# Transformer layer with per-batch style modulation and top-2 expert routing

A Trainium2 kernel in raw Bass, and a series of changes to it. Each change is traced through the code, then its result is given.

Each engine runs its own instruction stream and is ordered against the others by counted semaphores only. `all_slots` walks 32 batches as a software pipeline: normalisation, attention scores built from split bf16 parts, softmax, feed-forward and routing work on different batches or pairs in one slot. Routed rows are scattered by indirect DMA into `rows_scr`, where every expert owns a region of `REGION` rows, and the vector engine then builds a table of expert and start row per 128-row tile. `all_tiles` walks these tiles, copying the expert's weights into `w_now`, a view of `score`, and scattering results to `y_scr`. A final loop adds both expert outputs of each token.

## The inputs

The reference program's inputs, by name, type and shape:

~~~text
x: float32 [32, 128, 128]
itok_B_34_63: int32 [32]
fside_Bx16xSxS_0: float32 [32, 16, 128, 128]
itok_B_6_14: int32 [32]
mask_Bx1xSxS_bk0: bool [32, 1, 128, 128]
L0_cond_W_ada: float32 [128, 256]
L0_cond_b_ada: float32 [256]
L0_cond_Wq: float32 [128, 128]
L0_cond_bq: float32 [128]
L0_cond_Wk: float32 [128, 128]
L0_cond_bk: float32 [128]
L0_cond_Wv: float32 [128, 128]
L0_cond_bv: float32 [128]
L0_cond_Wo: float32 [128, 128]
L0_cond_bo: float32 [128]
L0_cond_W1: float32 [128, 512]
L0_cond_b1: float32 [512]
L0_cond_W2: float32 [512, 128]
L0_cond_b2: float32 [128]
L0_cond_g2: float32 [128]
L0_cond_beta2: float32 [128]
L1_cond_ln_g: float32 [128]
L1_cond_ln_b: float32 [128]
L1_cond_subj_emb: float32 [32, 64]
L1_cond_hyp_w1: float32 [64, 128]
L1_cond_hyp_b1: float32 [128]
L1_cond_hyp_w2: float32 [128, 128]
L1_cond_hyp_b2: float32 [128]
L1_cond_sty_w1: float32 [128, 64]
L1_cond_sty_b1: float32 [64]
L1_cond_sty_w2: float32 [64, 256]
L1_cond_sty_b2: float32 [256]
L1_cond_router_w: float32 [128, 8]
L1_cond_exp_w1: float32 [8, 128, 512]
L1_cond_exp_b1: float32 [8, 512]
L1_cond_exp_w2: float32 [8, 512, 128]
L1_cond_exp_b2: float32 [8, 128]
~~~

## The kernel

This version passes the check below. Parts that the changes do not touch are left out, as marked.

~~~python
from contextlib import ExitStack
import numpy as np
import concourse.bass as bass
from concourse import mybir
ALU = mybir.AluOpType
ACT = mybir.ActivationFunctionType
AX = mybir.AxisListType
F32 = mybir.dt.float32
BF16 = mybir.dt.bfloat16
I32 = mybir.dt.int32
U32 = mybir.dt.uint32
U8 = mybir.dt.uint8
P = 128
NB = 32
H, HD = 16, 8
FF = 512
NCH = FF // P
E = 8
TOPK = 2
SLOTS = 8
Q_PART = [0, 0, 0, 1, 1, 1, 2, 2]
K_PART = [0, 1, 2, 0, 1, 2, 0, 1]
BK = 64 + NCH
VC = HD + 1
VW = 8 * VC
MASKED = -3.0e38
W_WIDTH = [2 * P, P, P, P, P, P, 64, 8]
W_AT = [sum(W_WIDTH[:k]) for k in range(len(W_WIDTH))]
W_COLS = sum(W_WIDTH)
ROW = 138
DEST, GATE = 136, 137
TOKENS = NB * P
REGION = TOKENS + P
MAX_TILES = TOPK * TOKENS // P + E - 1
TILES = -(-MAX_TILES // 4) * 4
NOWHERE = 4 * TOPK * TOKENS
EPS, EPS_T = 1e-5, 1e-8
# ... lines 38 to 40 left out
N_COLS = 15
class At:
    def __init__(self, unit, i, c, count=None):
        self.unit, self.i, self.c = unit, i, c
        self.count = count or (NB if unit == 4 else NB // 2)
    @property
    def v(self):
        return self.i * self.unit + self.c
    def ring(self, r):
        return self.c % r
    def turn(self, r):
        return self.i * (self.unit // r) + self.c // r
    def __bool__(self):
        return not isinstance(self.i, int) or 0 <= self.v < self.count
class Slot:
    def __init__(self, i, b):
        self.i, self.b, self.odd = i, b, b % 2 == 1
    def tile(self, lag):
        return At(4, self.i, self.b - lag, TILES)
    def batch(self, lag):
        return At(4, self.i, self.b - lag)
    def pair(self, ahead):
        return At(2, self.i, (self.b + ahead) // 2)
def wait(eng, sem, value):
    if not isinstance(value, int) or value > 0:
        eng.wait_ge(sem, value)
def wait_first(eng, *options):
    for exists, sem, value in options:
        if exists:
            wait(eng, sem, value)
            return
def settle(eng, n):
    if not isinstance(n.i, int):
        eng.nop(nofuse=True)
FIRST_SLOT, LOOP_FROM, LOOP_TO, LAST_SLOT = -4, 2, 6, 38
def all_slots(eng, slot, after=None):
    for s in range(FIRST_SLOT, 4 * LOOP_FROM):
        slot(Slot(s // 4, s % 4))
        if after and s in after:
            after[s]()
    with eng.Fori(LOOP_FROM, LOOP_TO) as i:
        for b in range(4):
            slot(Slot(i, b))
    for s in range(4 * LOOP_TO, LAST_SLOT + 1):
        slot(Slot(s // 4, s % 4))
def all_tiles(eng, slot):
    for s in range(0, 8):
        slot(Slot(s // 4, s % 4))
    with eng.Fori(2, TILES // 4) as i:
        for b in range(4):
            slot(Slot(i, b))
    for s in range(TILES, TILES + 4):
        slot(Slot(s // 4, s % 4))
def build(nc, a, out, phases=3):
    ctx = ExitStack()
    with ctx:
        def sb(name, shape, dt=F32):
            return ctx.enter_context(nc.sbuf_tensor(name, shape, dt))
        def sem(name):
            return ctx.enter_context(nc.semaphore(name))
        part_scr = nc.dram_tensor("part_scr", (2, 6, P, 2 * P), BF16, kind="Internal").ap()
        rows_scr = nc.dram_tensor("rows_scr", (E * REGION, ROW), F32, kind="Internal").ap()
        y_scr = nc.dram_tensor("y_scr", (TOPK * TOKENS + P, P), F32, kind="Internal").ap()
# ... lines 104 to 137 left out
        pad_i = sb("pad_i", [P, E], I32)
        base_e = sb("base_e", [P, E])
        run = sb("run", [P, 4, 4 + E])
        past = sb("past", [P, 3, E])
# ... lines 142 to 195 left out
        def res(n):
            return resid[:, bass.ds(n.v, 1), :].rearrange("p o d -> p (o d)")
        def bank(name):
            return ctx.enter_context(nc.psum_tensor(name, [P, 512], F32))
# ... lines 200 to 202 left out
        m0, m1, m2 = bank("m0"), bank("m1"), bank("m2")
        w_loaded, c_loaded, e_loaded = sem("w_loaded"), sem("c_loaded"), sem("e_loaded")
        const_ready = sem("const_ready")
        dve_const = sem("dve_const")
        pre_dve, pre_act, pre_pe, style_dve = sem("pre_dve"), sem("pre_act"), sem("pre_pe"), sem("style_dve")
        x_loaded = [sem(f"x_loaded{r}") for r in range(2)]
        mask_loaded = [sem(f"mask_loaded{r}") for r in range(2)]
        bias_loaded = [sem(f"bias_loaded{r}") for r in range(4)]
        parts_stored = sem("parts_stored")
        stack_loaded = [sem(f"stack_loaded{r}") for r in range(2)]
        (p_xt, p_xb, p_qk, p_v, p_s, p_t, p_pv, p_den, p_ct, p_wo, p_n2, p_up, p_dn, p_zt, p_rr, p_pos) = (
            sem(n) for n in ("p_xt", "p_xb", "p_qk", "p_v", "p_s", "p_t", "p_pv", "p_den", "p_ct", "p_wo", "p_n2",
                             "p_up", "p_dn", "p_zt", "p_rr", "p_pos"))
        (a_xt, a_qk, a_exp, a_c, a_ct, a_h2, a_tanh, a_ht, a_rr, a_gate, a_hf, a_mask,
         a_part) = (
            sem(n) for n in ("a_xt", "a_qk", "a_exp", "a_c", "a_ct", "a_h2", "a_tanh", "a_ht", "a_rr", "a_gate", "a_hf",
                             "a_mask", "a_part"))
        (v_statf, v_xn, v_xb, v_v, v_part, v_s, v_ctx, v_x2, v_n2, v_u, v_gelu, v_x3, v_z, v_statt,
         v_hf, v_route, v_pos) = (
            sem(n) for n in ("v_statf", "v_xn", "v_xb", "v_v", "v_part", "v_s", "v_ctx", "v_x2", "v_n2",
                             "v_u", "v_gelu", "v_x3", "v_z", "v_statt", "v_hf", "v_route", "v_pos"))
        v_gates = sem("v_gates")
        v_mv, v_posc, v_hf3, v_rt = sem("v_mv"), sem("v_posc"), sem("v_hf3"), sem("v_rt")
        (g_rf, g_r2, g_r3, g_rt, g_sub, g_b2) = (sem(n) for n in ("g_rf", "g_r2", "g_r3", "g_rt", "g_sub", "g_b2"))
        g_rows = [sem(f"g_rows{r}") for r in range(2)]
        z_rows, z_rows_sp, t_tab, mp_tab = sem("z_rows"), sem("z_rows_sp"), sem("t_tab"), sem("mp_tab")
        b1_ready = sem("b1_ready")
        B1_STEPS = 14
        TAB_STEPS = 15
        rows_loaded = [sem(f"rows_loaded{r}") for r in range(4)]
        (mp_t, mp_up, mp_dn, ma_ht, ma_relu, ma_y, mv_meta, mv_w, mv_y) = (
            sem(n) for n in ("mp_t", "mp_up", "mp_dn", "ma_ht", "ma_relu", "ma_y", "mv_meta", "mv_w", "mv_y"))
        y_out = [sem(f"y_out{r}") for r in range(4)]
        y_loaded = [sem(f"y_loaded{r}") for r in range(4)]
        summed, stored = sem("summed"), sem("stored")
        N_C, N_E, N_W = 3, 3 + E, 8
        PART = P * 2 * P
        w_now = [score[:, r].rearrange("p h t -> p (h t)")[:, 0:EXPERT] for r in range(4)]
        block = ctx.enter_context(nc.Block())
        @block.sync
        def _(sp):
            def load(dst, src, sem_):
                sp.dma_start(dst, src).then_inc(sem_, 16)
            load(ints[:], a["ints"].rearrange("(o k) b -> o k b", o=1).broadcast_to((P, 2, NB)), c_loaded)
            load(cols[:], a["cols"], c_loaded)
            load(x_in[:, 0], a["x"][0:2].rearrange("b t d -> t b d"), x_loaded[0])
            load(w_sq[:], a["w_sq"], c_loaded)
# ... lines 250 to 257 left out
            def load_x(j):
                wait(sp, v_xn, 2 * (j.v - 1))
                settle(sp, j)
                sp.dma_start(x_in[:, j.ring(2)], a["x"][bass.ds(j.v * 2, 2)].rearrange("b t d -> t b d")).then_inc(
                    x_loaded[j.ring(2)], 16)
            def load_mask(j):
                wait(sp, a_mask, j.v - 1)
                settle(sp, j)
                sp.dma_start(mask_u8[:, j.ring(2)], a["mask"][bass.ds(j.v * 2, 2)].rearrange("b q k -> q b k")).then_inc(
                    mask_loaded[j.ring(2)], 16)
            def load_bias(n):
                wait(sp, p_t, 4 * (n.v - 3))
                settle(sp, n)
                for h0 in (0, 8):
                    sp.dma_start(score[:, n.ring(4), h0:h0 + 8],
                                 a["bias"][bass.ds(n.v, 1), h0:h0 + 8].rearrange("o h q k -> q (o h) k")).then_inc(
                        bias_loaded[n.ring(4)], 16)
            def store_parts(j):
                if not isinstance(j.v, int) or j.v >= 2:
                    sp.wait_ge(stack_loaded[j.ring(2)], 16 * 12 * (j.turn(2)))
                settle(sp, j)
                sp.wait_ge(v_part, 4 * (j.v + 1))
                settle(sp, j)
                for half in range(2):
                    sp.dma_start(part_scr[j.ring(2), 3 * half:3 * half + 3].rearrange("a p t -> p a t"),
                                 qk_p[:, :, half, :]).then_inc(parts_stored, 16)
            def load_stack(j):
                r = j.ring(2)
                sp.wait_ge(parts_stored, 32 * (j.v + 1))
                settle(sp, j)
                wait(sp, p_s, 8 * (j.v - 1))
                settle(sp, j)
                base = r * 6 * PART
                for hh in range(2):
                    for s0, n_sl in ((0, 3), (3, 3), (6, 2)):
                        rows = slice(64 * hh + HD * s0, 64 * hh + HD * (s0 + n_sl))
                        q_src = bass.AP(tensor=part_scr.tensor, offset=base + Q_PART[s0] * PART + hh * 64 * 2 * P,
                                        ap=[[0, n_sl], [8 * 2 * P, HD], [1, 8 * 2 * P]])
                        k_src = bass.AP(tensor=part_scr.tensor, offset=base + 3 * PART + hh * 64 * 2 * P,
                                        ap=[[PART, n_sl], [8 * 2 * P, HD], [1, 8 * 2 * P]])
                        sp.dma_start(q_st[rows, r].rearrange("p a t -> p (a t)"), q_src).then_inc(stack_loaded[r], 16)
                        sp.dma_start(k_st[rows, r, hh].rearrange("p a t -> p (a t)"), k_src).then_inc(stack_loaded[r], 16)
            def load_experts():
                sp.dma_start(w_e[:, :, X_W1:X_W2], a["exp_w1"].rearrange("e p n -> p e n")).then_inc(e_loaded, 16)
                for e in range(E):
                    sp.dma_start(w_e[:, e, X_W2:X_B1].rearrange("p (c n) -> p c n", c=NCH),
                                 a["exp_w2"][e].rearrange("(c p) n -> p c n", p=P)).then_inc(e_loaded, 16)
                sp.dma_start(w_e[:, :, X_B1:X_B2], a["exp_b1"]).then_inc(e_loaded, 16)
                sp.dma_start(w_e[:, :, X_B2:EXPERT],
                             a["exp_b2"].rearrange("(o e) n -> o e n", o=1).broadcast_to((P, E, P))).then_inc(e_loaded, 16)
            def slot(s):
                if isinstance(s.i, int) and 4 * s.i + s.b == 2:
                    load_experts()
                if not s.odd and s.pair(8):
                    j = s.pair(8)
                    if not isinstance(j.v, int) or j.v >= 2:
                        load_x(j)
                if not s.odd:
                    if s.pair(2):
                        load_stack(s.pair(2))
                    if s.pair(2):
                        load_mask(s.pair(2))
                if s.batch(-2):
                    load_bias(s.batch(-2))
                if s.odd and s.pair(3):
                    store_parts(s.pair(3))
            all_slots(sp, slot)
            sp.wait_ge(t_tab, 2)
            for e in range(E // 2, E):
                first = sp.value_load(pad_i[0:1, e:e + 1], min_val=0, max_val=E * REGION - P)
                sp.dma_start(rows_scr[bass.ds(first, P), :], zero_row[:, :]).then_inc(z_rows_sp, 16)
            for r in range(2):
                sp.wait_ge(g_rows[r], 32 * NB // 2)
            sp.wait_ge(z_rows, 16 * E // 2)
            sp.wait_ge(z_rows_sp, 16 * E // 2)
            sp.wait_ge(t_tab, TAB_STEPS)
            def load_rows(n):
                wait(sp, mp_t, n.v - 3)
                settle(sp, n)
                wait(sp, mv_meta, n.v - 3)
                settle(sp, n)
                first = sp.value_load(tab[0:1, 1, bass.ds(n.v, 1)], min_val=0, max_val=E * REGION - P)
                sp.dma_start(rows_in[:, n.ring(4)], rows_scr[bass.ds(first, P), :]).then_inc(rows_loaded[n.ring(4)], 16)
            load_rows(At(4, 0, 0, TILES))
            load_rows(At(4, 0, 1, TILES))
            def tile_slot(s):
                if s.tile(-2):
                    load_rows(s.tile(-2))
# ... lines 346 to 359 left out
        def _(pool):
            def step(ins, n):
                ins.then_inc(const_ready, 1)
                pool.wait_ge(const_ready, n)
            step(nc.gpsimd.memset(ident[:], 0.0), 1)
            step(nc.gpsimd.affine_select(out=ident[:], in_=ident[:], compare_op=ALU.not_equal, fill=1.0, base=0,
# ... lines 366 to 377 left out
            step(nc.gpsimd.iota(count[:], pattern=[[REGION, E]], base=0, channel_multiplier=0,
                                allow_small_or_imprecise_dtypes=True), 10)
            step(nc.gpsimd.iota(base_e[:], pattern=[[-(REGION // P), E]], base=0, channel_multiplier=0,
                                allow_small_or_imprecise_dtypes=True), 11)
            step(nc.gpsimd.memset(run[:], 0.0), 12)
# ... lines 383 to 388 left out
            def sub(n, half):
                pool.wait_ge(v_s, 4 * n.v + 2 * half + 2)
                h0 = 8 * half
                sl = score[:, n.ring(4), h0:h0 + 8, :]
                nc.gpsimd.tensor_tensor(sl, sl, top[:, n.ring(2), h0:h0 + 8].unsqueeze(2).broadcast_to((P, 8, P)),
                                        ALU.subtract).then_inc(g_sub, 1)
            def slot(s):
# ... lines 396 to 411 left out
                if n:
# ... lines 413 to 415 left out
                    for k in range(TOPK):
                        nc.gpsimd.indirect_dma_start(
                            rows_scr[:, :], bass.IndirectOffsetOnAxis(ap=slot_i[:, n.ring(2), k:k + 1], axis=0),
                            row[:, n.ring(2), k, :], None).then_inc(g_rows[n.ring(2)], 16)
                if s.batch(0):
                    sub(s.batch(0), 0)
                n = s.batch(4)
                if n:
                    pool.wait_ge(v_statt, 3 * n.v + 3)
                    nc.gpsimd.tensor_tensor(rs_t[:, n.ring(2):n.ring(2) + 1], mv_t[:, n.ring(2), 1:2], m_half[:, 0:1],
                                            ALU.pow).then_inc(g_rt, 1)
                if not s.odd and s.pair(6):
                    j = s.pair(6)
                    pool.wait_ge(v_statf, 4 * j.v + 4)
                    nc.gpsimd.tensor_tensor(rs_f[:, j.ring(2)], mv_f[:, j.ring(2), :, 1], m_half[:, 0:2],
                                            ALU.pow).then_inc(g_rf, 1)
            for c in (0, ):
                j = At(2, 0, c)
                pool.wait_ge(v_statf, 4 * j.v + 4)
                nc.gpsimd.tensor_tensor(rs_f[:, j.ring(2)], mv_f[:, j.ring(2), :, 1], m_half[:, 0:2],
                                        ALU.pow).then_inc(g_rf, 1)
            all_slots(pool, slot)
            pool.wait_ge(t_tab, 2)
            for e in range(E // 2):
                nc.gpsimd.indirect_dma_start(rows_scr[:, :], bass.IndirectOffsetOnAxis(ap=pad_i[:, e:e + 1], axis=0),
                                             zero_row[:, :], None).then_inc(z_rows, 16)
            def tile_slot(s):
                n = s.tile(3)
                if n:
                    pool.wait_ge(ma_y, n.v + 1)
                    settle(pool, n)
                    nc.gpsimd.indirect_dma_start(
                        y_scr[:, :], bass.IndirectOffsetOnAxis(ap=dest_i[:, n.ring(4):n.ring(4) + 1], axis=0),
                        y_g[:, n.ring(4)], None, bounds_check=TOPK * TOKENS - 1,
                        oob_is_err=False).then_inc(y_out[n.ring(4)], 16)
            all_tiles(pool, tile_slot)
        @block.scalar
        def _(act):
            def once(ins):
                ins.then_inc(pre_act, 1)
# ... lines 456 to 461 left out
            def style_1():
                act.wait_ge(pre_pe, 4)
                once(nc.scalar.activation(pre[:, 7], t_ps[0][:, 0:NB], ACT.Relu, bias=cols[:, C_HB1:C_HB1 + 1]))
            def style_2():
                act.wait_ge(pre_pe, 5)
                once(nc.scalar.activation(pre[:, 8], t_ps[1][:, 0:NB], ACT.Identity, bias=cols[:, C_HB2:C_HB2 + 1]))
            def style_3():
                act.wait_ge(pre_pe, 6)
                once(nc.scalar.activation(pre[0:64, 9], c_ps[0:64, 0:NB], ACT.Relu, bias=cols[0:64, C_SB1:C_SB1 + 1]))
            def style_4():
                act.wait_ge(pre_pe, 8)
                once(nc.scalar.activation(beta[:], t_ps[1][:, 0:NB], ACT.Identity, bias=cols[:, C_SB2B:C_SB2B + 1]))
            def style_5():
                act.wait_ge(style_dve, 4)
                once(nc.scalar.activation(pre[:, 10], pre[:, 1], ACT.Exp))
                act.wait_ge(pre_act, 8)
                once(nc.scalar.activation(pre[:, 11], pre[:, 10], ACT.Ln, bias=1.0))
            def exps(n, c):
                act.wait_ge(p_t, 4 * n.v + c + 1)
                wait(act, p_pv, 4 * n.v + c - 1)
                nc.scalar.activation(prob[:, c % 2], t_ps[c % 2][:, :], ACT.Exp).then_inc(a_exp, 1)
            def slot(s):
# ... lines 484 to 489 left out
                if n:
                    act.wait_ge(p_rr, n.v + 1)
                    wait(act, g_rows[n.ring(2)], 32 * n.turn(2))
                    nc.scalar.activation(row[:, n.ring(2), :, 0:P + E],
                                         m0[:, 0:P + E].unsqueeze(1).broadcast_to((P, TOPK, P + E)),
                                         ACT.Copy).then_inc(a_rr, 1)
                p = s.batch(1)
                if p:
                    exps(p, 0)
                if not s.odd and s.pair(4):
                    j = s.pair(4)
                    act.wait_ge(p_xt, j.v + 1)
# ... lines 502 to 504 left out
                    for b in range(2):
                        nc.scalar.activation(x_t[:, j.ring(2), b * P:(b + 1) * P], m0[:, b * P:(b + 1) * P],
                                             ACT.Identity, bias=shift[:, bass.ds(j.v * 2 + b, 1)],
                                             scale=scale1[:, bass.ds(j.v * 2 + b, 1)]).then_inc(a_xt, 1)
                if s.odd and s.pair(3):
                    j = s.pair(3)
                    act.wait_ge(p_qk, j.v + 1)
# ... lines 512 to 564 left out
            all_slots(act, slot, {-3: style_1, -2: style_2, -1: style_3, 0: style_4, 1: style_5})
            act.wait_ge(t_tab, TAB_STEPS)
            def tile_slot(s):
                n = s.tile(0)
# ... lines 569 to 572 left out
                n = s.tile(1)
                if n:
                    act.wait_ge(mp_up, n.v + 1)
                    wait(act, mp_dn, n.v - 1)
                    for c in range(NCH):
                        ins = nc.scalar.activation(hid[:, n.ring(2), c], s_ps[n.ring(2)][:, c * P:(c + 1) * P], ACT.Relu,
                                                   bias=w_now[n.ring(4)][:, X_B1 + c:X_B1 + c + 1])
                    ins.then_inc(ma_relu, 1)
                n = s.tile(2)
                if n:
                    act.wait_ge(mv_y, n.v + 1)
                    wait(act, y_out[n.ring(4)], 16 * n.turn(4))
                    nc.scalar.activation(y_g[:, n.ring(4)], y_b[:, n.ring(2)], ACT.Copy,
# ... lines 586 to 588 left out
        def _(dve):
            seen = [0]
            def once(ins):
                ins.then_inc(pre_dve, 1)
                seen[0] += 1
                dve.wait_ge(pre_dve, seen[0])
            def stats_f(j, between=()):
# ... lines 596 to 607 left out
                wait(dve, g_rf, j.v - 1)
                nc.vector.tensor_scalar(mv_f[:, r, :, 1], mv_f[:, r, :, 1], EPS, None, ALU.add).then_inc(v_statf, 2)
            stats_f(At(2, 0, 0))
            dve.wait_ge(c_loaded, 16 * N_C)
            dve.wait_ge(const_ready, 10)
            once(nc.vector.tensor_copy(pre[:, 0], ints[:, 0]))
            once(nc.vector.tensor_scalar(pre[:, 0], pre[:, 0], 0.01, 4000.0, ALU.mult, ALU.mult))
# ... lines 615 to 627 left out
            nc.vector.tensor_scalar(pre[:, 2], cols[:, C_PHASE:C_PHASE + 1].broadcast_to((P, NB)), two_pi, None,
                                    ALU.mult).then_inc(dve_const, 1)
            dve.wait_ge(dve_const, 1)
            nc.vector.tensor_tensor(pre[:, 4], pre[:, 3], pre[:, 2], ALU.add).then_inc(dve_const, 1)
            dve.wait_ge(dve_const, 2)
            once(nc.vector.tensor_scalar(pre[:, 4], pre[:, 4], float(np.float32(3.1415925)),
                                         -float(np.float32(3.1415925)), ALU.min, ALU.max))
# ... lines 635 to 641 left out
            def style(ins):
                styled[0] += 1
                ins.then_inc(style_dve, 1)
                dve.wait_ge(style_dve, styled[0])
            def style_0():
                dve.wait_ge(pre_pe, 3)
                style(nc.vector.tensor_copy(pre[0:64, 3], c_ps[0:64, 0:NB]))
            def style_4():
                dve.wait_ge(pre_pe, 7)
                style(nc.vector.tensor_scalar(gamma[:, :, 0], t_ps[0][:, 0:NB], cols[:, C_SB2G:C_SB2G + 1], None,
                                              ALU.add))
                style(nc.vector.tensor_scalar(pre[:, 0], gamma[:, :, 0], -1.0, None, ALU.mult))
                style(nc.vector.tensor_tensor(pre[:, 1], pre[:, 0], gamma[:, :, 0], ALU.min))
            def style_5():
                dve.wait_ge(pre_act, 9)
                style(nc.vector.scalar_tensor_tensor(gamma[:, :, 0], gamma[:, :, 0], 0.0, pre[:, 11],
                                                     ALU.max, ALU.add))
                style(nc.vector.tensor_scalar(gamma[:, :, 0], gamma[:, :, 0], EPS_T, None, ALU.add))
                style(nc.vector.tensor_scalar(gamma[:, :, 1], gamma[:, :, 0], -1.0, None, ALU.mult))
            def norm_f(j):
                r = j.ring(2)
                dve.wait_ge(g_rf, j.v + 1)
                wait(dve, p_xt, j.v)
                for b in range(2):
                    nc.vector.tensor_scalar(x_n[:, b], x_in[:, r, b], mv_f[:, r, b, 0:1], rs_f[:, r, b:b + 1],
                                            ALU.subtract, ALU.mult).then_inc(v_xn, 1)
            def scores(n, c, *between):
                between = list(between) + [None] * (4 - len(between))
                if n:
                    if c == 0:
                        dve.wait_ge(bias_loaded[n.ring(4)], 32 * (n.turn(4) + 1))
                        wait(dve, g_sub, 2 * (n.v - 1))
                    dve.wait_ge(p_s, 4 * n.v + c + 1)
                    settle(dve, n)
                for k, step in enumerate(between):
                    if n:
                        h = 4 * c + k
                        ins = nc.vector.tensor_tensor_reduce(
                            score[:, n.ring(4), h, :], s_ps[c % 2][:, k * P:(k + 1) * P], score[:, n.ring(4), h, :],
                            1.0, -3.4e38, ALU.add, ALU.max, top[:, n.ring(2), h:h + 1])
                        if k == 3:
                            ins.then_inc(v_s, 1)
                    if step:
                        step()
            def stats(n, src, st, mv, eps, s_, k):
                if not n:
                    return ()
                def first():
                    if k == 4:
                        dve.wait_ge(s_, k * n.v + 1)
                        settle(dve, n)
                    nc.vector.bn_stats(st[:], src).then_inc(s_, 1)
                def second():
                    dve.wait_ge(s_, k * n.v + k - 2)
                    settle(dve, n)
                    nc.vector.bn_aggr(mv[:, n.ring(2)], st[:]).then_inc(s_, 1)
                def third():
                    dve.wait_ge(s_, k * n.v + k - 1)
                    nc.vector.tensor_scalar(mv[:, n.ring(2), 1:2], mv[:, n.ring(2), 1:2], eps, None,
                                            ALU.add).then_inc(s_, 1)
                return first, second, third
            norm_f(At(2, 0, 0))
            made = [0]
            def make(ins):
                made[0] += 1
                ins.then_inc(b1_ready, 1)
                dve.wait_ge(b1_ready, made[0])
# ... lines 709 to 721 left out
            def slot(s):
# ... lines 723 to 746 left out
                if n:
                    dve.wait_ge(a_gate, n.v + 1)
                    wait(dve, g_rows[n.ring(2)], 32 * n.turn(2))
                    for k in range(TOPK):
                        nc.vector.tensor_scalar(row[:, n.ring(2), k, GATE:GATE + 1], gate[:, 1:2], k - 0.5, 0.5,
# ... lines 752 to 764 left out
                    def pick_rows(n=n, hot_n=hot_n):
                        nc.vector.tensor_tensor(pick[:], hot_n, pos[:].unsqueeze(1).broadcast_to((P, TOPK, E)),
                                                ALU.mult).then_inc(v_posc, 1)
                    def sum_rows(n=n):
                        dve.wait_ge(v_posc, 5 * n.v + 2)
                        nc.vector.tensor_reduce(slot_f[:], pick[:], AX.X, ALU.add).then_inc(v_posc, 1)
                    def put_dest(n=n):
                        nc.vector.tensor_copy(row[:, n.ring(2), :, DEST],
                                              dest_tab[:, bass.ds(n.v, 1), :]).then_inc(v_posc, 2)
                    def put_rows(n=n):
                        dve.wait_ge(v_posc, 5 * n.v + 5)
                        nc.vector.tensor_copy(slot_i[:, n.ring(2)], slot_f[:]).then_inc(v_pos, 1)
                    scores(s.batch(0), 1, pick_rows, sum_rows, put_dest, put_rows)
                else:
                    scores(s.batch(0), 1)
                if not s.odd and s.pair(4):
                    j = s.pair(4)
                    dve.wait_ge(p_xb, j.v + 1)
                    nc.vector.tensor_tensor(resid[:, bass.ds(j.v * 2, 2), :],
                                            m0[:, 0:2 * P].rearrange("p (b d) -> p b d", b=2),
                                            bo_bc.unsqueeze(1).broadcast_to((P, 2, P)), ALU.add).then_inc(v_xb, 1)
                if s.odd and s.pair(1):
                    j = s.pair(1)
                    dve.wait_ge(p_v, j.v + 1)
# ... lines 789 to 819 left out
                    def find(n=n, lg=lg):
                        dve.wait_ge(v_rt, 4 * n.v + 1)
                        settle(dve, n)
                        nc.vector.max_index(ix8[:], top8[:], lg).then_inc(v_rt, 1)
                        wait(dve, a_gate, n.v)
                        nc.vector.tensor_tensor(gate[:, 0:1], top8[:, 1:2], top8[:, 0:1],
                                                ALU.subtract).then_inc(v_route, 2)
                    def to_float(n=n):
                        dve.wait_ge(v_rt, 4 * n.v + 2)
                        nc.vector.tensor_copy(ix_f[:], ix8[:, 0:TOPK]).then_inc(v_rt, 1)
                    def one_hot(n=n):
                        dve.wait_ge(v_rt, 4 * n.v + 3)
                        nc.vector.tensor_tensor(hot[:, n.ring(2)], ix_f[:].unsqueeze(2).broadcast_to((P, TOPK, E)),
                                                iota_e[:].unsqueeze(1).broadcast_to((P, TOPK, E)),
                                                ALU.is_equal).then_inc(v_rt, 1)
                    def both_hot(n=n):
                        dve.wait_ge(v_rt, 4 * n.v + 4)
                        wait(dve, p_pos, n.v)
                        nc.vector.tensor_tensor(hot_b[:], hot[:, n.ring(2), 0], hot[:, n.ring(2), 1],
                                                ALU.add).then_inc(v_route, 1)
# ... lines 840 to 843 left out
                if n:
                    dve.wait_ge(a_tanh, n.v + 1)
                    wait(dve, p_dn, n.v)
                    nc.vector.scalar_tensor_tensor(act_1[:], up_t[:], 1.0,
                                                   m2[:, :].rearrange("p (c t) -> p c t", c=NCH),
                                                   ALU.add, ALU.mult).then_inc(v_gelu, 1)
                if s.odd and s.pair(5):
                    norm_f(s.pair(5))
                if s.odd and s.pair(3):
                    j = s.pair(3)
                    dve.wait_ge(a_part, j.v + 1)
# ... lines 855 to 861 left out
                scores(s.batch(0), 3, *(stats(n, res(n), stat_2, mv_2, EPS, v_x2, 4) if n else ()))
                if s.odd and s.pair(3):
                    dve.wait_ge(v_part, 4 * j.v + 2)
                    nc.vector.tensor_copy(flat[1], qk_r[:]).then_inc(v_part, 1)
                    dve.wait_ge(v_part, 4 * j.v + 3)
                    nc.vector.tensor_tensor(flat[2], qk_r[:], flat[1], ALU.subtract).then_inc(v_part, 1)
                n = s.batch(4)
                if n:
                    dve.wait_ge(a_ht, n.v + 1)
                    settle(dve, n)
                chain = list(stats(n, h_t[:, n.ring(2)], stat_t, mv_t, EPS_T, v_statt, 3)) if n else []
                if chain:
                    chain.pop(0)()
                if not s.odd and s.pair(6):
                    stats_f(s.pair(6), chain)
                for step in chain:
                    step()
            def pad_values():
                dve.wait_ge(const_ready, 11)
                nc.vector.tensor_scalar(base_e[:], base_e[:], 0.5 - 0.5 / P, None, ALU.add).then_inc(dve_const, 1)
                nc.vector.memset(v_pad[:].rearrange("p r t h c -> p (r t h c)"), 0.0).then_inc(dve_const, 1)
                dve.wait_ge(dve_const, 4)
                for r in range(4):
                    for t in range(2):
                        nc.vector.memset(bass.AP(tensor=v_pad, offset=(r * 2 + t) * 8 * VW + HD,
                                                 ap=[[4 * 2 * 8 * VW, P], [VW + VC, 8], [1, 1]]), 1.0).then_inc(dve_const, 1)
            all_slots(dve, slot, {-4: lambda: (style_0(), pad_values()), -2: lambda: b1_part(0), -1: lambda: b1_part(1),
                                  0: style_4, 1: style_5, 2: lambda: b1_part(2)})
            steps = [0]
            def table(ins, n=1):
                steps[0] += n
                ins.then_inc(t_tab, n)
                dve.wait_ge(t_tab, steps[0])
            V = nc.vector
            dve.wait_ge(v_pos, 2 * NB)
            dve.wait_ge(const_ready, 12)
            table(V.tensor_scalar(pad_f[:], count[:], iota_p[:, 0:1], None, ALU.add))
            table(V.tensor_copy(pad_i[:], pad_f[:]))
            table(V.scalar_tensor_tensor(run[:, 0, 4:], count[:], 1.0 / P, base_e[:], ALU.mult, ALU.add))
            table(V.tensor_scalar(run[:, 0, 4:], run[:, 0, 4:], magic, magic, ALU.add, ALU.subtract))
            for k in range(3):
                table(V.tensor_tensor(run[:, k + 1, 4:], run[:, k, 4:], run[:, k, 4 - 2 ** k:4 + E - 2 ** k], ALU.add))
            table(V.tensor_scalar(past[:, 1], run[:, 0, 4:], -float(P), float(REGION), ALU.mult, ALU.add))
            table(V.tensor_scalar(past[:, 0, 0:E - 1], run[:, 3, 4:3 + E], iota_p[:, 0:1], None, ALU.is_le))
            table(V.tensor_reduce(tc[:, 0:1], past[:, 0, 0:E - 1], AX.X, ALU.add))
            table(V.tensor_tensor(past[:, 2, 0:E - 1], past[:, 0, 0:E - 1], past[:, 1, 0:E - 1], ALU.mult))
            table(V.tensor_reduce(tc[:, 1:2], past[:, 2, 0:E - 1], AX.X, ALU.add))
            table(V.scalar_tensor_tensor(tc[:, 2:3], iota_p[:], float(P), tc[:, 1:2], ALU.mult, ALU.add))
            table(V.tensor_tensor(tc[:, 3:4], tc[:, 2:3], count[:, E - 1:E], ALU.min))
            dve.wait_ge(mp_tab, 1)
            table(V.tensor_copy(tab[:], c_ps[0:1, 0:2 * P].rearrange("p (k t) -> p k t", k=2)))
            assert steps[0] == TAB_STEPS
            dve.wait_ge(e_loaded, 16 * N_E)
            def tile_slot(s):
                n = s.tile(0)
                if n:
                    r = n.ring(4)
                    e = dve.value_load(tab[0:1, 0, bass.ds(n.v, 1)], min_val=0, max_val=E - 1)
                    wait(dve, mv_y, n.v - 3)
                    nc.vector.tensor_copy(w_now[r], w_e[:, bass.ds(e, 1), :].rearrange("p o f -> p (o f)")).then_inc(mv_w, 1)
                n = s.tile(2)
                if n:
                    dve.wait_ge(mp_dn, n.v + 1)
                    wait(dve, ma_y, n.v - 1)
                    nc.vector.tensor_tensor(y_b[:, n.ring(2)], [m0, m1][n.ring(2)][:, 0:P],
                                            w_now[n.ring(4)][:, X_B2:EXPERT], ALU.add).then_inc(mv_y, 1)
                n = s.tile(0)
                if n:
                    r = n.ring(4)
                    dve.wait_ge(rows_loaded[r], 16 * (n.turn(4) + 1))
                    wait(dve, y_out[r], 16 * n.turn(4))
                    nc.vector.tensor_copy(dest_i[:, r:r + 1], rows_in[:, r, DEST:DEST + 1])
                    nc.vector.tensor_copy(gate_m[:, r:r + 1], rows_in[:, r, GATE:GATE + 1]).then_inc(mv_meta, 1)
            all_tiles(dve, tile_slot)
            for c in range(4):
                dve.wait_ge(y_loaded[c], 32)
                for k in range(TOPK):
# ... lines 939 to 942 left out
        def _(pe):
# ... lines 944 to 949 left out
            pe.wait_ge(pre_dve, 12)
            mm(c_ps[0:64, 0:NB], subj[:], pre[0:NB, 2], start=True, stop=True).then_inc(pre_pe, 1)
            def style_1():
                pe.wait_ge(style_dve, 1)
                mm(t_ps[0][:, 0:NB], hyp_w1, pre[0:64, 3], start=True, stop=True).then_inc(pre_pe, 1)
            def style_2():
                pe.wait_ge(pre_act, 4)
                mm(t_ps[1][:, 0:NB], hyp_w2, pre[:, 7], start=True, stop=True).then_inc(pre_pe, 1)
            def style_3():
                pe.wait_ge(pre_act, 5)
                mm(c_ps[0:64, 0:NB], sty_w1, pre[:, 8], start=True, stop=True).then_inc(pre_pe, 1)
                pe.wait_ge(const_ready, 18)
            def style_4():
                pe.wait_ge(pre_act, 6)
                mm(t_ps[0][:, 0:NB], sty_w2[:, 0:P], pre[0:64, 9], start=True, stop=True).then_inc(pre_pe, 1)
                mm(t_ps[1][:, 0:NB], sty_w2[:, P:2 * P], pre[0:64, 9], start=True, stop=True).then_inc(pre_pe, 1)
                pe.wait_ge(style_dve, 2)
                pe.wait_ge(pre_act, 7)
                pe.wait_ge(dve_const, 12)
            def scores(n, c):
                j_r, b = (n.c // 2) % 2, n.c % 2
                if c == 0:
                    pe.wait_ge(stack_loaded[j_r], 16 * 12 * (n.i + n.c // 4 + 1))
                    pe.wait_ge(a_mask, n.i * 2 + n.c // 2 + 1)
                wait(pe, v_s, 4 * n.v + c - 1)
                ps = s_ps[c % 2]
                mm(ps[:, :], ident_b[:], mask_b[:, j_r, b].unsqueeze(1).broadcast_to((P, 4, P)), start=True, stop=False,
                   skip_group_check=True)
                for k in range(2):
                    pr = 2 * c + k
                    ins = mm(ps[:, k * 2 * P:(k + 1) * 2 * P], q_st[:, j_r, pr, b * P:(b + 1) * P],
                             k_st[:, j_r, :, pr, b * P:(b + 1) * P], start=False, stop=True,
                             skip_group_check=True)
                ins.then_inc(p_s, 1)
            def turn(n, c):
                if c % 2 == 0:
                    pe.wait_ge(g_sub, 2 * n.v + c // 2 + 1)
                wait(pe, a_exp, 4 * n.v + c - 1)
                for k in range(4):
                    ins = pe.transpose(t_ps[c % 2][:, k * P:(k + 1) * P], score[:, n.ring(4), 4 * c + k, :], ident[:])
                ins.then_inc(p_t, 1)
            def values(n, c):
                if c == 0:
                    wait(pe, a_c, n.v)
                    pe.wait_ge(v_v, n.v + 1)
                pe.wait_ge(a_exp, 4 * n.v + c + 1)
                for k in range(4):
                    h = 4 * c + k
                    ins = mm(c_ps[0:VW, (h // 8) * P:(h // 8 + 1) * P], v_pad[:, n.ring(4), h // 8, h % 8, :],
                             prob[:, c % 2, k * P:(k + 1) * P], start=(h % 8 == 0), stop=(h % 8 == 7))
                ins.then_inc(p_pv, 1)
            def slot(s):
# ... lines 1002 to 1007 left out
                zt5 = (s.batch(5), a_ht, s.batch(5).v + 1)
                if not s.odd and s.pair(4):
                    j = s.pair(4)
                    pe.wait_ge(v_xn, 2 * j.v + 2)
# ... lines 1012 to 1014 left out
                    ins.then_inc(p_xt, 1)
                if s.odd and s.pair(3):
                    j = s.pair(3)
                    pe.wait_ge(a_xt, 2 * j.v + 2)
# ... lines 1019 to 1037 left out
                if p:
                    turn(p, 1)
                if not s.odd and s.pair(4):
                    j = s.pair(4)
                    pe.wait_ge(a_xt, 2 * j.v + 2)
                    for b in range(2):
                        ins = pe.transpose(m0[:, b * P:(b + 1) * P], x_t[:, j.ring(2), b * P:(b + 1) * P], ident[:])
                    ins.then_inc(p_xb, 1)
                if s.odd and s.pair(1):
                    j = s.pair(1)
                    wait_first(pe, (s.pair(3), a_qk, 2 * s.pair(3).v + 2), rr6, zt5)
# ... lines 1049 to 1071 left out
                if s.batch(4):
                    d = s.batch(4)
                    pe.wait_ge(v_z, d.v + 1)
                    wait_first(pe, (not s.odd and s.pair(4), v_xb, s.pair(4).v + 1),
                               (s.odd and s.pair(1), v_v, 2 * s.pair(1).v + 2), rr6, zt5)
                    pe.transpose(m0[:, 0:P], z_3[:], ident[:]).then_inc(p_zt, 1)
                if s.batch(2):
# ... lines 1079 to 1107 left out
            all_slots(pe, slot, {-3: style_1, -2: style_2, -1: style_3, 0: style_4,
                                 2: lambda: pe.wait_ge(b1_ready, B1_STEPS)})
            pe.wait_ge(t_tab, TAB_STEPS - 1)
            mm(c_ps[0:1, 0:P], tc[:, 0:1], ident[:], start=True, stop=True)
            mm(c_ps[0:1, P:2 * P], tc[:, 3:4], ident[:], start=True, stop=True).then_inc(mp_tab, 1)
            pe.wait_ge(t_tab, TAB_STEPS)
            pe.wait_ge(e_loaded, 16 * N_E)
            def tile_slot(s):
                n = s.tile(1)
# ... lines 1117 to 1124 left out
                n = s.tile(0)
# ... lines 1126 to 1129 left out
                n = s.tile(2)
                if n:
                    pe.wait_ge(ma_relu, n.v + 1)
                    wait(pe, mv_y, n.v - 1)
                    for c in range(NCH):
                        ins = mm([m0, m1][n.ring(2)][:, 0:P], hid[:, n.ring(2), c],
                                 w_now[n.ring(4)][:, X_W2 + c * P:X_W2 + (c + 1) * P],
                                 start=(c == 0), stop=(c == NCH - 1))
                    ins.then_inc(mp_dn, 1)
            all_tiles(pe, tile_slot)
def kernel(**inputs):
    import concourse.bacc as _bacc
    from concourse.bass_utils import run_bass_kernel_spmd as _run
    def heads_last(w):
        return w.reshape(w.shape[:-1] + (8, 2, HD)).transpose(*range(w.ndim - 1), w.ndim, w.ndim + 1, w.ndim - 1).reshape(
            w.shape)
# ... lines 1146 to 1172 left out
    a = {k[3:-5]: nc.dram_tensor(k, v.shape, mybir.dt.from_np(v.dtype), kind="ExternalInput").ap()
         for k, v in arrays.items()}
    out = nc.dram_tensor("out_0_dram", (NB, P, P), F32, kind="ExternalOutput").ap()
# ... lines 1176 to 1179 left out
~~~

## The check

Each version is built for the chip and then run in the instruction-level simulator with its race detector on. The run must end, and the outputs must be finite and agree with the reference within bounds. A version can fail by a data race (a PSUM bank conflict among them), a semaphore race, a deadlock, NaN or inf, wrong values, a read of memory that it has not written, or a refusal by the build. The simulator fills memory that was never written with NaN and refuses most reads of bytes that still belong to an earlier tile.

## Change 1, to the kernel above

~~~diff
--- before.py
+++ after.py
@@ -917,7 +917,7 @@
                 if n:
                     r = n.ring(4)
                     e = dve.value_load(tab[0:1, 0, bass.ds(n.v, 1)], min_val=0, max_val=E - 1)
-                    wait(dve, mv_y, n.v - 3)
+                    wait(dve, mp_dn, n.v - 3)
                     nc.vector.tensor_copy(w_now[r], w_e[:, bass.ds(e, 1), :].rearrange("p o f -> p (o f)")).then_inc(mv_w, 1)
                 n = s.tile(2)
                 if n:
@@ -965,7 +965,7 @@
                 mm(t_ps[1][:, 0:NB], sty_w2[:, P:2 * P], pre[0:64, 9], start=True, stop=True).then_inc(pre_pe, 1)
                 pe.wait_ge(style_dve, 2)
                 pe.wait_ge(pre_act, 7)
-                pe.wait_ge(dve_const, 12)
+                pe.wait_ge(dve_const, 11)
             def scores(n, c):
                 j_r, b = (n.c // 2) % 2, n.c % 2
                 if c == 0:
~~~

The vector engine's refill of `w_now[r]` now waits on `mp_dn` instead of `mv_y`, and the tensor engine's `style_4` waits for `dve_const` at 11 instead of 12. Two things are to be checked: whether every read of the old `w_now[r]`, including `X_B2`, is finished before the refill writes it, and whether every ones-column `memset` of `v_pad` is ordered before the matmuls in `values`.

`w_now[r]` is a view of `score[:, r]`. The vector engine's add reads `w_now[n.ring(4)][:, X_B2:EXPERT]` behind `dve.wait_ge(mp_dn, n.v + 1)` and then raises `mv_y`. Tile 4 is the first to reuse ring 0, and its refill in slot 4 now waits for `mp_dn` at 1. Tile 0's add in slot 2 is released by that same value, so the value exists before the add has run. It covers the `X_W2` matmul and, through `ma_relu`, the `X_B1` reads, but not the add. The write to `score` races with that read. Six Vector instructions lie between the two, and the Trainium skill's VectorE page reports that one removes even a same-engine read-after-write, so the check's rule is broken rather than a chip's data.

`dve_const` stands at 2 before `pad_values`, at 4 after the zero `memset`, and at 12 after eight ones `memset`s. At 11 only `r = 3`, `t = 1` is outside. Batch 3 reads it behind `a_exp`, `p_t`, `g_sub` and `v_s`, and slot 3's `v_s` increments follow that `memset` on one in-order queue. This place holds.

Verdict: it fails with a data race.

Result: the version failed with a data race.

~~~text
RaceCondition: Single-core race (core 0)
WRITE(score) without proper synchronization with prior op READ(score) which is DVE instruction #2324, but this WRITE is only synchronized with DVE instructions through #2323.
Prior Instruction I-5377 : DVE TensorTensor wait:S[mp_dn]>=1 out=[dt.float32@y_b_set:[[256, 128], [1, 128]]] in=[dt.float32@m0_set:[[512, 128], [1, 128]], dt.float32@score_set+1028:[[8192, 128], [1, 128]]] op=AluOpType.add  update:S[mv_y]++1
Current Instruction I-5412 : DVE TensorCopy out=[dt.float32@score_set:[[8192, 128], [1, 1156]]] in=[dt.float32@w_e_set:R[DVE_tmp_5417][[9248, 128], [1, 1156]]]  update:S[mv_w]++1
~~~

## Change 2, to the kernel above

~~~diff
--- before.py
+++ after.py
@@ -877,10 +877,8 @@
                 for step in chain:
                     step()
             def pad_values():
-                dve.wait_ge(const_ready, 11)
-                nc.vector.tensor_scalar(base_e[:], base_e[:], 0.5 - 0.5 / P, None, ALU.add).then_inc(dve_const, 1)
                 nc.vector.memset(v_pad[:].rearrange("p r t h c -> p (r t h c)"), 0.0).then_inc(dve_const, 1)
-                dve.wait_ge(dve_const, 4)
+                dve.wait_ge(dve_const, 3)
                 for r in range(4):
                     for t in range(2):
                         nc.vector.memset(bass.AP(tensor=v_pad, offset=(r * 2 + t) * 8 * VW + HD,
@@ -965,7 +963,7 @@
                 mm(t_ps[1][:, 0:NB], sty_w2[:, P:2 * P], pre[0:64, 9], start=True, stop=True).then_inc(pre_pe, 1)
                 pe.wait_ge(style_dve, 2)
                 pe.wait_ge(pre_act, 7)
-                pe.wait_ge(dve_const, 12)
+                pe.wait_ge(dve_const, 11)
             def scores(n, c):
                 j_r, b = (n.c // 2) % 2, n.c % 2
                 if c == 0:
~~~

The change removes the constant added to `base_e` in `pad_values`, with its wait, and lowers two `dve_const` waits by one. Two things are to be checked: whether `run[:, 0, 4:]` still gets each expert's row count rounded up to whole tiles, and whether `dve_const` at 3 and 11 covers the zero `memset` of `v_pad` and all its ones-column writes.

`count` starts at `REGION` times e and `base_e` at `-(REGION // P)`, which is -33, times e. The row count c of an expert therefore enters `run[:, 0, 4:]` as c / 128 with nothing added. The next line adds and subtracts `magic`, which rounds to the nearest whole number. The removed `0.5 - 0.5 / P`, 0.49609375, made that a ceiling. Now a remainder of 1 to 63 rows is rounded down.

For experts 0 to 6, `past` and `tc` then pass to the next expert one tile early. `load_rows` never fetches the partial tile, and its destinations never reach the scatter into `y_scr`. That tensor is `Internal`, so those rows are still unwritten when the final sum takes both results of every token: NaN in the simulator.

`dve_const` is 2 before `pad_values` and 3 after the zero `memset`; eight ones `memset`s make 11. Both lowered waits cover the `v_pad` writes that they covered before, and `dve.wait_ge(const_ready, 12)` still orders the iota of `base_e` before its read.

Verdict: it produces NaN or inf.

Result: the version produced NaN or inf.

~~~text
NonfiniteError: y_scr has 5120 nan elements, 3.90625%
~~~

## Change 3, to the kernel above

~~~diff
--- before.py
+++ after.py
@@ -224,10 +224,12 @@
         v_gates = sem("v_gates")
         v_mv, v_posc, v_hf3, v_rt = sem("v_mv"), sem("v_posc"), sem("v_hf3"), sem("v_rt")
         (g_rf, g_r2, g_r3, g_rt, g_sub, g_b2) = (sem(n) for n in ("g_rf", "g_r2", "g_r3", "g_rt", "g_sub", "g_b2"))
-        g_rows = [sem(f"g_rows{r}") for r in range(2)]
-        z_rows, z_rows_sp, t_tab, mp_tab = sem("z_rows"), sem("z_rows_sp"), sem("t_tab"), sem("mp_tab")
+        g_rows = [sem(f"g_rows{r}") for r in range(4)]
+        z_rows, z_rows_sp, z_rows_act, t_tab, mp_tab = sem("z_rows"), sem("z_rows_sp"), sem("z_rows_act"), sem("t_tab"), sem("mp_tab")
         b1_ready = sem("b1_ready")
         B1_STEPS = 14
+        CONSTS = 27
+        PADS_POOL, PADS_SP = 1, 4
         TAB_STEPS = 15
         rows_loaded = [sem(f"rows_loaded{r}") for r in range(4)]
         (mp_t, mp_up, mp_dn, ma_ht, ma_relu, ma_y, mv_meta, mv_w, mv_y) = (
@@ -297,6 +299,9 @@
                                         ap=[[PART, n_sl], [8 * 2 * P, HD], [1, 8 * 2 * P]])
                         sp.dma_start(q_st[rows, r].rearrange("p a t -> p (a t)"), q_src).then_inc(stack_loaded[r], 16)
                         sp.dma_start(k_st[rows, r, hh].rearrange("p a t -> p (a t)"), k_src).then_inc(stack_loaded[r], 16)
+            load_mask(At(2, 0, 0))
+            load_bias(At(4, 0, 0))
+            load_bias(At(4, 0, 1))
             def load_experts():
                 sp.dma_start(w_e[:, :, X_W1:X_W2], a["exp_w1"].rearrange("e p n -> p e n")).then_inc(e_loaded, 16)
                 for e in range(E):
@@ -315,9 +320,9 @@
                 if not s.odd:
                     if s.pair(2):
                         load_stack(s.pair(2))
-                    if s.pair(2):
+                    if s.pair(2) and not (isinstance(s.i, int) and s.pair(2).v == 0):
                         load_mask(s.pair(2))
-                if s.batch(-2):
+                if s.batch(-2) and not (isinstance(s.i, int) and s.batch(-2).v < 2):
                     load_bias(s.batch(-2))
                 if s.odd and s.pair(3):
                     store_parts(s.pair(3))
~~~

The change issues the first mask load and first two bias loads before the slots, skips them there, and adds semaphores and constants. Two things are to be checked: whether `mask_u8[:, 0]` and `score[:, 0:2]` are free of other accesses when the early loads land, and whether each load is still issued exactly once, so that `mask_loaded` and `bias_loaded` reach the counts waited for.

`load_bias` guards its ring with `wait(sp, p_t, 4 * (n.v - 3))` and `load_mask` with `wait(sp, a_mask, j.v - 1)`. For batches 0 and 1 and pair 0 the values are -12, -8 and -1, for which `wait` emits nothing, early or late: each load is the first occupant of its ring. The vector engine's `scores` touches `score` behind `bias_loaded` at 32, `sub` follows through `v_s`, and `turn` through `g_sub`. The `w_now` refills come after `all_slots`. The next occupants wait too: batch 4 for `p_t` at 4, pair 2 for `a_mask` at 1. The buffers are free.

Among the even slots, which alone reach `load_mask`, `s.pair(2).v` is 0 only in slot -2, and `s.batch(-2).v` is 0 and 1 in slots -2 and -1. The guards skip exactly these three loads, and inside `Fori` `s.i` is no int, so nothing is skipped there. `At(2, 0, 0)`, `At(4, 0, 0)` and `At(4, 0, 1)` give rings 0, 0 and 1, as the skipped calls did. Each bias ring still gains 32 per batch and each mask ring 16 per pair. `g_rows` is still indexed by `n.ring(2)`, so its counts stand.

Verdict: it passes the check.

Result: the version passed the check.

## Change 4, to the kernel above

~~~diff
--- before.py
+++ after.py
@@ -965,7 +965,7 @@
                 mm(t_ps[1][:, 0:NB], sty_w2[:, P:2 * P], pre[0:64, 9], start=True, stop=True).then_inc(pre_pe, 1)
                 pe.wait_ge(style_dve, 2)
                 pe.wait_ge(pre_act, 7)
-                pe.wait_ge(dve_const, 12)
+                pe.wait_ge(dve_const, 11)
             def scores(n, c):
                 j_r, b = (n.c // 2) % 2, n.c % 2
                 if c == 0:
~~~

The tensor engine's wait on `dve_const` in `style_4` is lowered from 12 to 11. Two things are to be checked: whether the increments counted by 11 include every write to `v_pad` that needs this wait, and whether the `v_v` wait in `values` orders any remaining `memset` of `v_pad` before the matmul that reads it.

`dve_const` stands at 2 before `pad_values`, as `dve.wait_ge(dve_const, 2)` shows. The `base_e` `tensor_scalar` makes 3 and the zero `memset` of `v_pad` makes 4, and `dve.wait_ge(dve_const, 4)` holds the eight ones `memset`s behind that fill. They bring the count to 12. The value 11 takes in the zero fill and seven ones writes; the one outside is `r = 3`, `t = 1`.

That write sets the ones in `v_pad[:, 3, 1]`, which `values` reads first for batch 3. Before any of its matmuls stand `pe.wait_ge(v_v, n.v + 1)`, at 4, and `pe.wait_ge(a_exp, 4 * n.v + c + 1)`, at 13. The second is enough alone: `exps` needs `p_t` at 13, `turn` needs `g_sub` at 7, and `sub` needs `v_s` at 14. The vector engine raises `v_s` to 14 in `scores` of slot 3, while `pad_values` runs right after slot -4. The Trainium skill's PSUM page states that the VectorE queue is strict FIFO and that an engine-attached increment fires on completion, so the last `memset` lies before that increment and before the matmul.

Verdict: it passes the check.

Result: the version passed the check.

## Change 5, on top of change 4

~~~diff
--- before.py
+++ after.py
@@ -877,10 +877,8 @@
                 for step in chain:
                     step()
             def pad_values():
-                dve.wait_ge(const_ready, 11)
-                nc.vector.tensor_scalar(base_e[:], base_e[:], 0.5 - 0.5 / P, None, ALU.add).then_inc(dve_const, 1)
                 nc.vector.memset(v_pad[:].rearrange("p r t h c -> p (r t h c)"), 0.0).then_inc(dve_const, 1)
-                dve.wait_ge(dve_const, 4)
+                dve.wait_ge(dve_const, 3)
                 for r in range(4):
                     for t in range(2):
                         nc.vector.memset(bass.AP(tensor=v_pad, offset=(r * 2 + t) * 8 * VW + HD,
@@ -917,7 +915,7 @@
                 if n:
                     r = n.ring(4)
                     e = dve.value_load(tab[0:1, 0, bass.ds(n.v, 1)], min_val=0, max_val=E - 1)
-                    wait(dve, mv_y, n.v - 3)
+                    wait(dve, mp_dn, n.v - 3)
                     nc.vector.tensor_copy(w_now[r], w_e[:, bass.ds(e, 1), :].rearrange("p o f -> p (o f)")).then_inc(mv_w, 1)
                 n = s.tile(2)
                 if n:
~~~

The change removes the constant added to `base_e`, lowers the `dve_const` wait in `pad_values` to 3, and makes the refill of `w_now[r]` wait on `mp_dn` instead of `mv_y`. Two things are to be checked: whether all reads of the old `w_now[r]`, including `X_B2`, finish before the refill, and whether `run[:, 0, 4:]` still holds tile counts rounded up for every expert.

The refill of tile n overwrites the weights of tile n - 4 in `score[:, r]`. The `X_W2` matmul raises `mp_dn` itself, and it waits for `ma_relu`, so the `X_B1` reads are behind `mp_dn` too. The `X_B2` read belongs to the vector engine's add, which waits for `mp_dn` and raises `mv_y`. For tile 4 the refill asks for `mp_dn` at 1, the very value that releases tile 0's add. That value is reached before the add runs, so the write to `score` in slot 4 is not ordered behind the add's read in slot 2. Six Vector instructions separate them on a FIFO queue, so the detector's rule is broken rather than a chip's data.

`base_e` is now -33 times e, so `run[:, 0, 4:]` holds c / 128 rounded to nearest. A remainder of 1 to 63 drops the last tile of experts 0 to 6 and leaves rows of `y_scr` unwritten. This second fault surfaces only when `y_scr` is read back for the final sum; the racing refill comes first. `dve_const` at 3 and 11 matches 2 + 1 and eight more.

Verdict: it fails with a data race.

Result: the version failed with a data race.

~~~text
RaceCondition: Single-core race (core 0)
WRITE(score) without proper synchronization with prior op READ(score) which is DVE instruction #2323, but this WRITE is only synchronized with DVE instructions through #2322.
Prior Instruction I-5375 : DVE TensorTensor wait:S[mp_dn]>=1 out=[dt.float32@y_b_set:[[256, 128], [1, 128]]] in=[dt.float32@m0_set:[[512, 128], [1, 128]], dt.float32@score_set+1028:[[8192, 128], [1, 128]]] op=AluOpType.add  update:S[mv_y]++1
Current Instruction I-5410 : DVE TensorCopy out=[dt.float32@score_set:[[8192, 128], [1, 1156]]] in=[dt.float32@w_e_set:R[DVE_tmp_5415][[9248, 128], [1, 1156]]]  update:S[mv_w]++1
~~~
